# Serving one more 1000-row table by one-hot look-up in the first batch group only, with its gather kept for the later groups

A Trainium2 kernel in raw Bass, reviewed for correctness before it was run.

## The reference

~~~python
import numpy as np
import jax
import jax.numpy as jnp
def _softmax(x, axis=-1):
    return jax.nn.softmax(x, axis=axis)
def _gelu(x):
    return jax.nn.gelu(x, approximate=True)
def _silu(x):
    return jax.nn.silu(x)
def _sigmoid(x):
    return jax.nn.sigmoid(x)
def _layernorm(x, axis=-1, eps=1e-05):
    m = jnp.mean(x, axis=axis, keepdims=True)
    v = jnp.var(x, axis=axis, keepdims=True)
    return (x - m) / jnp.sqrt(v + eps)
def _scatter_add(tgt, idx, src, axis=0):
    return tgt.at[idx].add(src)
def _segment_sum(src, seg, n):
    return jax.ops.segment_sum(src, seg, n)
kernel_name = 'mk_dlrm_tower_d1_rec_r8_217162'
def setup_inputs(seed: int=0):
    np.random.seed(seed)
    _w = jnp.asarray
    def _rec_inputs():
        import jax
        import jax.numpy as jnp
        _tk = jax.random.key(seed)
        ids = jnp.stack([jax.random.randint(jax.random.fold_in(_tk, 200 + f), (2048,), 0, v, jnp.int32) for f, v in enumerate([125000, 12500, 1000, 1250, 1000, 1000, 1000, 12500, 1250, 12500, 1000, 12500, 1250, 1250, 12500, 1250, 1250, 1250, 1250, 12500, 12500, 12500, 1250, 1000, 1000, 1000])], axis=1)
        tbl_0 = 0.05 * jax.random.normal(jax.random.fold_in(_tk, 500 + 0), (125000, 128), jnp.float32)
        tbl_1 = 0.05 * jax.random.normal(jax.random.fold_in(_tk, 500 + 1), (12500, 128), jnp.float32)
        tbl_2 = 0.05 * jax.random.normal(jax.random.fold_in(_tk, 500 + 2), (1000, 128), jnp.float32)
        tbl_3 = 0.05 * jax.random.normal(jax.random.fold_in(_tk, 500 + 3), (1250, 128), jnp.float32)
        tbl_4 = 0.05 * jax.random.normal(jax.random.fold_in(_tk, 500 + 4), (1000, 128), jnp.float32)
        tbl_5 = 0.05 * jax.random.normal(jax.random.fold_in(_tk, 500 + 5), (1000, 128), jnp.float32)
        tbl_6 = 0.05 * jax.random.normal(jax.random.fold_in(_tk, 500 + 6), (1000, 128), jnp.float32)
        tbl_7 = 0.05 * jax.random.normal(jax.random.fold_in(_tk, 500 + 7), (12500, 128), jnp.float32)
        tbl_8 = 0.05 * jax.random.normal(jax.random.fold_in(_tk, 500 + 8), (1250, 128), jnp.float32)
        tbl_9 = 0.05 * jax.random.normal(jax.random.fold_in(_tk, 500 + 9), (12500, 128), jnp.float32)
        tbl_10 = 0.05 * jax.random.normal(jax.random.fold_in(_tk, 500 + 10), (1000, 128), jnp.float32)
        tbl_11 = 0.05 * jax.random.normal(jax.random.fold_in(_tk, 500 + 11), (12500, 128), jnp.float32)
        tbl_12 = 0.05 * jax.random.normal(jax.random.fold_in(_tk, 500 + 12), (1250, 128), jnp.float32)
        tbl_13 = 0.05 * jax.random.normal(jax.random.fold_in(_tk, 500 + 13), (1250, 128), jnp.float32)
        tbl_14 = 0.05 * jax.random.normal(jax.random.fold_in(_tk, 500 + 14), (12500, 128), jnp.float32)
        tbl_15 = 0.05 * jax.random.normal(jax.random.fold_in(_tk, 500 + 15), (1250, 128), jnp.float32)
        tbl_16 = 0.05 * jax.random.normal(jax.random.fold_in(_tk, 500 + 16), (1250, 128), jnp.float32)
        tbl_17 = 0.05 * jax.random.normal(jax.random.fold_in(_tk, 500 + 17), (1250, 128), jnp.float32)
        tbl_18 = 0.05 * jax.random.normal(jax.random.fold_in(_tk, 500 + 18), (1250, 128), jnp.float32)
        tbl_19 = 0.05 * jax.random.normal(jax.random.fold_in(_tk, 500 + 19), (12500, 128), jnp.float32)
        tbl_20 = 0.05 * jax.random.normal(jax.random.fold_in(_tk, 500 + 20), (12500, 128), jnp.float32)
        tbl_21 = 0.05 * jax.random.normal(jax.random.fold_in(_tk, 500 + 21), (12500, 128), jnp.float32)
        tbl_22 = 0.05 * jax.random.normal(jax.random.fold_in(_tk, 500 + 22), (1250, 128), jnp.float32)
        tbl_23 = 0.05 * jax.random.normal(jax.random.fold_in(_tk, 500 + 23), (1000, 128), jnp.float32)
        tbl_24 = 0.05 * jax.random.normal(jax.random.fold_in(_tk, 500 + 24), (1000, 128), jnp.float32)
        tbl_25 = 0.05 * jax.random.normal(jax.random.fold_in(_tk, 500 + 25), (1000, 128), jnp.float32)
        _rk = jax.random.fold_in(_tk, 7)
        r_dense_features = -0.000520686 + 1.00062 * jax.random.normal(jax.random.fold_in(_rk, 101), (2048, 128), jnp.float32)
        W_top1 = 0.0405887 * jax.random.normal(jax.random.fold_in(_tk, 801), (607, 512), jnp.float32)
        W_top2 = 0.0441942 * jax.random.normal(jax.random.fold_in(_tk, 802), (512, 256), jnp.float32)
        W_top3 = 0.0625 * jax.random.normal(jax.random.fold_in(_tk, 803), (256, 1), jnp.float32)
        b_top1 = jnp.zeros((512,), jnp.float32)
        b_top2 = jnp.zeros((256,), jnp.float32)
        return (r_dense_features, ids, tbl_0, tbl_1, tbl_2, tbl_3, tbl_4, tbl_5, tbl_6, tbl_7, tbl_8, tbl_9, tbl_10, tbl_11, tbl_12, tbl_13, tbl_14, tbl_15, tbl_16, tbl_17, tbl_18, tbl_19, tbl_20, tbl_21, tbl_22, tbl_23, tbl_24, tbl_25, W_top1, b_top1, W_top2, b_top2, W_top3)
    r_dense_features, ids, tbl_0, tbl_1, tbl_2, tbl_3, tbl_4, tbl_5, tbl_6, tbl_7, tbl_8, tbl_9, tbl_10, tbl_11, tbl_12, tbl_13, tbl_14, tbl_15, tbl_16, tbl_17, tbl_18, tbl_19, tbl_20, tbl_21, tbl_22, tbl_23, tbl_24, tbl_25, W_top1, b_top1, W_top2, b_top2, W_top3 = _rec_inputs()
    def _L0_rec_setup():
        import jax, jax.numpy as jnp
        import numpy as np
        NUM_SPARSE = 26
        EMBED_DIM = 128
        BATCH = 2048
        key = jax.random.key(seed)
        k1, k2 = jax.random.split(key)
        dense_features = jax.random.normal(k1, (BATCH, EMBED_DIM), dtype=jnp.float32)
        sparse_features = jax.random.normal(k2, (BATCH, NUM_SPARSE, EMBED_DIM), dtype=jnp.float32)
        return {'dense_features': dense_features, 'sparse_features': sparse_features}
    _L0_rec_all = _L0_rec_setup()
    _L0_rec_in = {k: v for k, v in _L0_rec_all.items() if k in ()}
    del _L0_rec_all
    return {'r_dense_features': r_dense_features, 'ids': ids, 'tbl_0': tbl_0, 'tbl_1': tbl_1, 'tbl_2': tbl_2, 'tbl_3': tbl_3, 'tbl_4': tbl_4, 'tbl_5': tbl_5, 'tbl_6': tbl_6, 'tbl_7': tbl_7, 'tbl_8': tbl_8, 'tbl_9': tbl_9, 'tbl_10': tbl_10, 'tbl_11': tbl_11, 'tbl_12': tbl_12, 'tbl_13': tbl_13, 'tbl_14': tbl_14, 'tbl_15': tbl_15, 'tbl_16': tbl_16, 'tbl_17': tbl_17, 'tbl_18': tbl_18, 'tbl_19': tbl_19, 'tbl_20': tbl_20, 'tbl_21': tbl_21, 'tbl_22': tbl_22, 'tbl_23': tbl_23, 'tbl_24': tbl_24, 'tbl_25': tbl_25, 'W_top1': W_top1, 'b_top1': b_top1, 'W_top2': W_top2, 'b_top2': b_top2, 'W_top3': W_top3}
def reference(r_dense_features, ids, tbl_0, tbl_1, tbl_2, tbl_3, tbl_4, tbl_5, tbl_6, tbl_7, tbl_8, tbl_9, tbl_10, tbl_11, tbl_12, tbl_13, tbl_14, tbl_15, tbl_16, tbl_17, tbl_18, tbl_19, tbl_20, tbl_21, tbl_22, tbl_23, tbl_24, tbl_25, W_top1, b_top1, W_top2, b_top2, W_top3):
    import jax
    import jax.numpy as jnp
    def _L0_rec_ref(dense_features, sparse_features):
        import jax, jax.numpy as jnp
        import numpy as np
        NUM_SPARSE = 26
        EMBED_DIM = 128
        BATCH = 2048
        F = NUM_SPARSE + 1
        combined = jnp.concatenate([dense_features[:, None, :], sparse_features], axis=1)
        interactions = jnp.einsum('bfd,bgd->bfg', combined, combined)
        iu, ju = jnp.triu_indices(F, k=1)
        interactions_flat = interactions[:, iu, ju]
        return jnp.concatenate([dense_features, interactions_flat], axis=1)
    e = jnp.stack([tbl_0[ids[:, 0]], tbl_1[ids[:, 1]], tbl_2[ids[:, 2]], tbl_3[ids[:, 3]], tbl_4[ids[:, 4]], tbl_5[ids[:, 5]], tbl_6[ids[:, 6]], tbl_7[ids[:, 7]], tbl_8[ids[:, 8]], tbl_9[ids[:, 9]], tbl_10[ids[:, 10]], tbl_11[ids[:, 11]], tbl_12[ids[:, 12]], tbl_13[ids[:, 13]], tbl_14[ids[:, 14]], tbl_15[ids[:, 15]], tbl_16[ids[:, 16]], tbl_17[ids[:, 17]], tbl_18[ids[:, 18]], tbl_19[ids[:, 19]], tbl_20[ids[:, 20]], tbl_21[ids[:, 21]], tbl_22[ids[:, 22]], tbl_23[ids[:, 23]], tbl_24[ids[:, 24]], tbl_25[ids[:, 25]]], axis=1)
    z = _L0_rec_ref(r_dense_features, e)
    z = z.reshape(z.shape[0], -1)
    h = jnp.concatenate([z, r_dense_features], axis=1)
    h = jnp.maximum(h @ W_top1 + b_top1, 0.0)
    h = jnp.maximum(h @ W_top2 + b_top2, 0.0)
    y = h @ W_top3
    return y
_drawn_inputs = setup_inputs
def setup_inputs(seed=0):
    import zlib
    import numpy as np
    out = dict(_drawn_inputs(seed))
    spreads = {'b_top1': (0.0, 0.1), 'b_top2': (0.0, 0.1)}
    factors = {}
    for name, (base, spread) in spreads.items():
        noise = np.random.default_rng([zlib.crc32(name.encode()), seed]).standard_normal(out[name].shape)
        drawn = base * np.exp(spread * noise) if base else spread * noise
        out[name] = jnp.asarray(drawn.astype(out[name].dtype))
    for name, factor in factors.items():
        out[name] = (out[name] * factor).astype(out[name].dtype)
    return out
~~~

## The kernel before

This version passed the check below.

~~~python
import concourse.bass as bass
from concourse import mybir
from contextlib import ExitStack
BATCH = 2048
P = 128
NUM_TABLES = 26
F = NUM_TABLES + 1
FM = F - 1
PAIRS = F * FM // 2
LOOKED_UP = (4, 5, 6, 10, 23, 24)
GATHERED = tuple(f for f in range(NUM_TABLES) if f not in LOOKED_UP)
ORDER = (0,) + tuple(1 + f for f in GATHERED + LOOKED_UP)
X = len(LOOKED_UP)
NG = len(GATHERED)
ROWS = 1000
KT = 8
KP = ROWS // KT
B = 32
TILES = 4
GROUPS = BATCH // (P * TILES)
ALL_TILES = GROUPS * TILES
GS = P * TILES
QUADS = P // 4
DUO_SAMPLES = 2 * P
CHUNKS = ((0, 1, 2), (3, 4, 5))
HALF = 2
TB = 4
NB = -(-NG // TB)
BATCH_SIZES = tuple(min(TB, NG - b * TB) for b in range(NB))
QB = 4
GB = QUADS // QB
ZC = [(c, min(P, PAIRS - c)) for c in range(0, PAIRS, P)]
PAIR_AT = [sum(FM - k for k in range(i)) for i in range(F)]
H1, H2 = 512, 256
H1C, H2C = H1 // P, H2 // P
USE_DENSE = H1C
USE_L2 = USE_DENSE + 1
USE_L3 = USE_L2 + H2C
USES = USE_L3 + 1
assert USES % 2 == 0 and NB % 2 == 1 and sum(len(c) for c in CHUNKS) == X
def counts(value):
    return not isinstance(value, int) or value > 0
def dlrm_kernel(nc, dense, ids_tiles, ids_rows, gathered_tables, looked_up_tables, w1, b1, w2, b2, w3,
                identity_c, row_numbers_c, out):
    f32 = mybir.dt.float32
    f32r = mybir.dt.float32r
    i32 = mybir.dt.int32
    ALU = mybir.AluOpType
    RELU = mybir.ActivationFunctionType.Relu
    ctx = ExitStack()
    with ctx:
        def sb(name, shape, dt=f32):
            return ctx.enter_context(nc.sbuf_tensor(name, shape, dt))
        def bank(name):
            return ctx.enter_context(nc.psum_tensor(name, [P, 512], f32))
        def sem(name):
            return ctx.enter_context(nc.semaphore(name))
        identity = sb("identity", [P, P])
        row_numbers = sb("row_numbers", [KP, KT])
        indices = sb("indices", [P, TILES, NUM_TABLES], i32)
        ids = [sb(f"ids{h}", [P, HALF, DUO_SAMPLES], i32) for h in range(2)]
        rows = sb("rows", [P, 2, NG, P])
        dense_rows = sb("dense_rows", [P, 2, P])
        table_hi = sb("table_hi", [KP, X, KT * P], f32r)
        table_lo = sb("table_lo", [KP, X, KT * P], f32r)
        onehot = sb("onehot", [KP, 2, KT, DUO_SAMPLES], f32r)
        rows_t = sb("rows_t", [P, TILES, QUADS, 4, B])
        dots = sb("dots", [P, QUADS, FM])
        turned = sb("turned", [P, FM, B])
        pairs = sb("pairs", [P, PAIRS])
        pairs_t = sb("pairs_t", [P, len(ZC), GS])
        dense_t = sb("dense_t", [P, GS])
        h1_t = sb("h1_t", [P, H1C, GS])
        h2_t = sb("h2_t", [P, H2C, GS])
        w1_sb = sb("w1_sb", [P, 1 + len(ZC), H1])
        w2_sb = sb("w2_sb", [P, H1C, H2])
        w3_sb = sb("w3_sb", [P, H2C])
        b1_sb = sb("b1_sb", [P, H1C])
        b2_sb = sb("b2_sb", [P, H2C])
        y_sb = sb("y_sb", [P, ALL_TILES])
        w1_dense2 = pairs_t[:, 2, :]
        staged = [h1_t[0:KP, 0:2, :].rearrange("p c n -> p (c n)"),
                  h1_t[0:KP, 2:4, :].rearrange("p c n -> p (c n)"),
                  pairs_t[0:KP, 0:2, :].rearrange("p c n -> p (c n)")]
        STAGED = len(staged)
        transpose_banks = [bank(f"transpose_bank{i}") for i in range(2)]
        lookup_banks = [bank(f"lookup_bank{i}") for i in range(2)]
        dots_banks = [bank(f"dots_bank{i}") for i in range(2)]
        layer_banks = [bank(f"layer_bank{i}") for i in range(2)]
        identity_loaded = sem("identity_loaded")
        numbers_loaded = sem("numbers_loaded")
        weights_loaded = sem("weights_loaded")
        table_staged = [sem(f"table_staged{s}") for s in range(STAGED)]
        hi_made = sem("hi_made")
        lo_made = sem("lo_made")
        memory_cleared = sem("memory_cleared")
        dense_weights_summed = sem("dense_weights_summed")
        indices_loaded = [sem(f"indices_loaded{t}") for t in range(TILES)]
        ids_loaded = [sem(f"ids_loaded{h}") for h in range(2)]
        dense_loaded = sem("dense_loaded")
        gathers_begun = sem("gathers_begun")
        gathered = [[sem(f"gathered{s}_{b}") for b in range(NB)] for s in range(2)]
        onehot_made = sem("onehot_made")
        looked_up = sem("looked_up")
        lookup_stored = sem("lookup_stored")
        transposed = sem("transposed")
        transposed_stored = sem("transposed_stored")
        dense_stored = sem("dense_stored")
        dots_done = sem("dots_done")
        dots_stored_act = sem("dots_stored_act")
        dots_stored_dve = sem("dots_stored_dve")
        dots_turned = sem("dots_turned")
        pairs_packed = sem("pairs_packed")
        pairs_transposed = sem("pairs_transposed")
        pairs_t_stored = sem("pairs_t_stored")
        layer_done = sem("layer_done")
        layer_stored = sem("layer_stored")
        out_stored = sem("out_stored")
        def looked_up_before(g, t, k=0):
            return (g * 2 + t // 2) * X + (len(CHUNKS[0]) if t % 2 else 0) + k
        def lookup_slot(t, k):
            return looked_up_before(0, t, k) % 2
        def uses_before(g, t):
            return 2 + (g * 2 + t // 2) * USES
        SHIFTS = (-1, USES - 2)
        def after(g, t):
            return (g, t + 1) if t + 1 < TILES else (g + 1, 0)
        BESIDE = ((2, 3), (4,), (), ())
        LAST = (GROUPS - 1, TILES - 1)
        block = ctx.enter_context(nc.Block())
        @block.sync
        def _(sp):
            def load_indices(g, t):
                tile = g * TILES + t
                if counts(tile - 3):
                    sp.wait_ge(transposed, (tile - 3) * NB)
                sp.dma_start(indices[:, t, :], ids_tiles[bass.ds(tile, 1), :, :].rearrange("a p f -> p (a f)")
                             ).then_inc(indices_loaded[t], 16)
            def load_dense(g, t):
                duo = g * 2 + t // 2
                if counts(duo):
                    sp.wait_ge(dense_stored, duo)
                sp.dma_start(dense_rows[:],
                             dense[bass.ds(duo * DUO_SAMPLES, DUO_SAMPLES), :].rearrange("(t p) d -> p t d", p=P)
                             ).then_inc(dense_loaded, 16)
            def load_ids(g, t, h):
                tables = CHUNKS[t % 2][h * HALF:(h + 1) * HALF]
                before = looked_up_before(g, t)
                made = before if h else before - len(CHUNKS[(t + 1) % 2]) + HALF
                if counts(made):
                    sp.wait_ge(onehot_made, made)
                sp.dma_start(ids[h][:, 0:len(tables), :],
                             ids_rows[tables[0]:tables[-1] + 1,
                                      bass.ds(g * GS + (t // 2) * DUO_SAMPLES, DUO_SAMPLES)]
                             .partition_broadcast(P)).then_inc(ids_loaded[h], 16)
            def load_tile(g, t):
                load_indices(g, t)
                load_ids(g, t, 0)
                load_ids(g, t, 1)
            def stage_table(x):
                s = x % STAGED
                if x >= STAGED:
                    sp.wait_ge(lo_made, x - STAGED + 1)
                full = KP // 16 * 16
                src = looked_up_tables[x].rearrange("(p k) d -> p (k d)", k=KT)
                sp.dma_start(staged[s][0:full, :], src[0:full, :]).then_inc(table_staged[s], 16)
                sp.dma_start(staged[s][full:KP, :], src[full:KP, :]).then_inc(table_staged[s], 16)
            load_indices(0, 0)
            stage_table(0)
            load_ids(0, 0, 0)
            sp.dma_start(row_numbers[:], row_numbers_c).then_inc(numbers_loaded, 16)
            stage_table(1)
            sp.dma_start(identity[:], identity_c).then_inc(identity_loaded, 16)
            load_dense(0, 0)
            stage_table(2)
            load_ids(0, 0, 1)
            stage_table(3)
            stage_table(4)
            load_indices(0, 1)
            for x in range(5, X):
                stage_table(x)
            load_ids(0, 1, 0)
            sp.dma_start(w1_sb[:, 0, :], w1[0:P, :]).then_inc(weights_loaded, 16)
            sp.dma_start(w1_dense2, w1[P:2 * P, :]).then_inc(weights_loaded, 16)
            for c, (at, n) in enumerate(ZC):
                sp.dma_start(w1_sb[0:n, 1 + c, :], w1[2 * P + at:2 * P + at + n, :]).then_inc(weights_loaded, 16)
            sp.dma_start(w2_sb[:], w2.rearrange("(c p) n -> p c n", p=P)).then_inc(weights_loaded, 16)
            sp.dma_start(w3_sb[:], w3).then_inc(weights_loaded, 16)
            sp.dma_start(b1_sb[:], b1).then_inc(weights_loaded, 16)
            sp.dma_start(b2_sb[:], b2).then_inc(weights_loaded, 16)
            load_indices(0, 2)
            load_ids(0, 1, 1)
            load_ids(0, 2, 0)
            load_ids(0, 2, 1)
            load_dense(0, 2)
            load_tile(0, 3)
            with sp.Fori(1, GROUPS) as g:
                for t in range(TILES):
                    load_tile(g, t)
                    if t % 2 == 0:
                        load_dense(g, t)
        WEIGHT_LOADS = 2 + len(ZC) + 4
        @block.gpsimd
        def _(pool):
            def gather_tile(g, t):
                tile = g * TILES + t
                pool.wait_ge(indices_loaded[t], (g + 1) * 16)
                if counts(tile - 1):
                    pool.wait_ge(transposed, (tile - 1) * NB)
                pool.sem_inc(gathers_begun, 1)
                for n, f in enumerate(GATHERED):
                    nc.gpsimd.indirect_dma_start(
                        rows[:, t % 2, n, :], None, gathered_tables[n],
                        bass.IndirectOffsetOnAxis(indices[:, t, f:f + 1], 0)
                    ).then_inc(gathered[t % 2][n // TB], 16)
            for t in range(TILES):
                gather_tile(0, t)
            with pool.Fori(1, GROUPS) as g:
                for t in range(TILES):
                    gather_tile(g, t)
        @block.tensor
        def _(pe):
            def transpose_pairs(g, t, stored, bank=0):
                tile = g * TILES + t
                pe.wait_ge(pairs_packed, tile + 1)
                pe.wait_ge(transposed_stored, stored)
                for c, (at, n) in enumerate(ZC):
                    last = nc.tensor.transpose(transpose_banks[bank][0:n, c * P:(c + 1) * P],
                                               pairs[:, at:at + n], identity[:])
                last.then_inc(pairs_transposed, 1)
            def transpose_features(g, t, b, bank=None):
                tile = g * TILES + t
                if b == 0:
                    if counts(tile):
                        pe.wait_ge(transposed_stored, tile * NB)
                elif b == 1:
                    if counts(tile - 1):
                        pe.wait_ge(pairs_t_stored, tile - 1)
                else:
                    pe.wait_ge(transposed_stored, tile * NB + b - (bank is None))
                pe.wait_ge(gathered[t % 2][b], (g * 2 + t // 2 + 1) * 16 * BATCH_SIZES[b])
                into = transpose_banks[(b + 1) % 2 if bank is None else bank]
                for i in range(BATCH_SIZES[b]):
                    last = nc.tensor.transpose(into[:, i * P:(i + 1) * P], rows[:, t % 2, b * TB + i, :],
                                               identity[:])
                last.then_inc(transposed, 1)
            def transpose_dense(duo, bank):
                pe.wait_ge(dense_loaded, (duo + 1) * 16)
                for t in range(2):
                    last = nc.tensor.transpose(layer_banks[bank][:, t * P:(t + 1) * P], dense_rows[:, t, :],
                                               identity[:])
                last.then_inc(layer_done, 1)
            def look_up(g, t, k):
                x = CHUNKS[t % 2][k]
                before = looked_up_before(g, t, k)
                pe.wait_ge(onehot_made, before + 1)
                if counts(before - 1):
                    pe.wait_ge(lookup_stored, before - 1)
                s = lookup_slot(t, k)
                if isinstance(before, int) and before < X:
                    pe.wait_ge(lo_made, x + 1)
                for n in range(KT):
                    for half in (table_hi, table_lo):
                        last = nc.tensor.matmul(lookup_banks[s][:, 0:DUO_SAMPLES],
                                                half[:, x, n * P:(n + 1) * P], onehot[:, s, n, :],
                                                start=(n == 0 and half is table_hi),
                                                stop=(n == KT - 1 and half is table_lo))
                last.then_inc(looked_up, 1)
            def dot_products(g, t):
                tile = g * TILES + t
                pe.wait_ge(transposed_stored, (tile + 1) * NB)
                pe.wait_ge(dense_stored, g * 2 + t // 2 + 1)
                pe.wait_ge(lookup_stored, (g * 2 + t // 2 + 1) * X)
                for i in range(GB):
                    if counts(tile * GB + i - 1):
                        pe.wait_ge(dots_stored_act, tile * GB + i - 1)
                        pe.wait_ge(dots_stored_dve, tile * GB + i - 1)
                    for b in range(QB):
                        quad = rows_t[:, t, i * QB + b, :, :]
                        last = nc.tensor.matmul(dots_banks[i % 2][0:3 * B + FM, b * 4 * FM:(b + 1) * 4 * FM],
                                                quad.rearrange("p j f -> p (j f)")[:, 1:1 + 3 * B + FM],
                                                quad[:, :, 0:FM], start=True, stop=True)
                    last.then_inc(dots_done, 1)
            def step(g, t):
                transpose_features(g, t, 0)
                transpose_features(g, t, 1)
                for k in range(len(CHUNKS[(t + 1) % 2])):
                    look_up(*after(g, t), k)
                    for b in BESIDE[k]:
                        transpose_features(g, t, b)
            def layer_1(g, t, outputs, n=DUO_SAMPLES, shift=0):
                before = uses_before(g, t)
                at = t * P
                for m in outputs:
                    pe.wait_ge(layer_stored, before + shift + m - 1)
                    into = layer_banks[(shift + m) % 2][:, 0:n]
                    nc.tensor.matmul(into, w1_sb[:, 0, m * P:(m + 1) * P], dense_t[:, at:at + n],
                                     start=True, stop=False)
                    for c, (_, k) in enumerate(ZC):
                        last = nc.tensor.matmul(into, w1_sb[0:k, 1 + c, m * P:(m + 1) * P],
                                                pairs_t[0:k, c, at:at + n], start=False,
                                                stop=(c == len(ZC) - 1))
                    last.then_inc(layer_done, 1)
            def layer_2(g, t, n=DUO_SAMPLES, shift=0, dense=True):
                before, first = uses_before(g, t), shift + USE_L2 - (not dense)
                at = t * P
                pe.wait_ge(layer_stored, before + shift + H1C)
                for m in range(H2C):
                    pe.wait_ge(layer_stored, before + first + m - 1)
                    into = layer_banks[(first + m) % 2][:, 0:n]
                    for c in range(H1C):
                        last = nc.tensor.matmul(into, w2_sb[:, c, m * P:(m + 1) * P], h1_t[:, c, at:at + n],
                                                start=(c == 0), stop=(c == H1C - 1))
                    last.then_inc(layer_done, 1)
            def layer_3(g, t, n=DUO_SAMPLES, shift=0, dense=True):
                use = shift + USE_L3 - (not dense)
                pe.wait_ge(layer_stored, uses_before(g, t) + use)
                at = t * P
                for a in range(n // P):
                    for c in range(H2C):
                        last = nc.tensor.matmul(layer_banks[use % 2][:, a:a + 1],
                                                h2_t[:, c, at + a * P:at + (a + 1) * P],
                                                w3_sb[:, c:c + 1], start=(c == 0), stop=(c == H2C - 1))
                last.then_inc(layer_done, 1)
            def next_dense(g, t):
                pe.wait_ge(layer_stored, uses_before(g, t) + USE_DENSE - 1)
                transpose_dense(g * 2 + t // 2 + 2, USE_DENSE % 2)
            for k in range(len(CHUNKS[0])):
                look_up(0, 0, k)
            pe.wait_ge(identity_loaded, 16)
            transpose_dense(0, 0)
            step(0, 0)
            pe.wait_ge(memory_cleared, 2)
            dot_products(0, 0)
            step(0, 1)
            transpose_pairs(0, 0, 2 * NB - 1)
            dot_products(0, 1)
            transpose_dense(1, 1)
            step(0, 2)
            pe.wait_ge(weights_loaded, WEIGHT_LOADS * 16)
            pe.wait_ge(dense_weights_summed, 1)
            with pe.Fori(0, GROUPS - 1) as g:
                T = g * TILES
                transpose_pairs(g, 1, (T + 3) * NB - 1)
                dot_products(g, 2)
                pe.wait_ge(pairs_t_stored, T + 2)
                layer_1(g, 0, range(H1C - 1))
                step(g, 3)
                layer_1(g, 0, (H1C - 1,))
                transpose_pairs(g, 2, (T + 4) * NB - 1)
                dot_products(g, 3)
                next_dense(g, 0)
                layer_2(g, 0)
                step(g + 1, 0)
                layer_3(g, 0)
                transpose_pairs(g, 3, (T + 5) * NB - 1)
                dot_products(g + 1, 0)
                pe.wait_ge(pairs_t_stored, T + 4)
                layer_1(g, 2, range(H1C - 1))
                step(g + 1, 1)
                layer_1(g, 2, (H1C - 1,))
                transpose_pairs(g + 1, 0, (T + 6) * NB - 1)
                dot_products(g + 1, 1)
                next_dense(g, 2)
                layer_2(g, 2)
                step(g + 1, 2)
                layer_3(g, 2)
            g, t = LAST
            batches_before = (ALL_TILES - 1) * NB
            transpose_pairs(g, 1, batches_before - 1)
            dot_products(g, 2)
            transpose_features(g, t, 0)
            transpose_features(g, t, 1)
            pe.wait_ge(pairs_t_stored, ALL_TILES - 2)
            layer_1(g, 0, range(H1C))
            transpose_features(g, t, 2)
            layer_2(g, 0, dense=False)
            transpose_features(g, t, 3)
            layer_3(g, 0, dense=False)
            transpose_pairs(g, 2, batches_before + NB - 2, bank=1)
            transpose_features(g, t, NB - 1, bank=0)
            pe.wait_ge(pairs_t_stored, ALL_TILES - 1)
            layer_1(g, 2, (0, 1), n=P, shift=SHIFTS[0])
            dot_products(g, t)
            layer_1(g, 2, (2, 3), n=P, shift=SHIFTS[0])
            layer_2(g, 2, n=P, shift=SHIFTS[0], dense=False)
            layer_3(g, 2, n=P, shift=SHIFTS[0], dense=False)
            transpose_pairs(g, t, ALL_TILES * NB, bank=1)
            pe.wait_ge(pairs_t_stored, ALL_TILES)
            layer_1(g, t, range(H1C), n=P, shift=SHIFTS[1])
            layer_2(g, t, n=P, shift=SHIFTS[1], dense=False)
            layer_3(g, t, n=P, shift=SHIFTS[1], dense=False)
        ACT_BLOCKS = ((0, 1, 2), (0, 1))
        DVE_BLOCKS = ((3,), (2, 3))
        def dots_block(i, j):
            return dots_banks[i % 2][B * j:B * j + FM, 0:QB * 4 * FM].rearrange(
                "p (b j f) -> p b j f", j=4, f=FM)[:, :, j, :]
        @block.scalar
        def _(act):
            def store_look_up(g, t, k):
                s = lookup_slot(t, k)
                act.wait_ge(looked_up, looked_up_before(g, t, k) + 1)
                pair = rows_t[:, t - t % 2:t - t % 2 + 2, :, :, 1 + NG + CHUNKS[t % 2][k]]
                nc.scalar.copy(pair.rearrange("p a q j -> p a j q"),
                               lookup_banks[s][:, 0:DUO_SAMPLES].rearrange("p (a j q) -> p a j q", a=2, j=4)
                               ).then_inc(lookup_stored, 1)
            def store_features(g, t, b, bank=None):
                into = transpose_banks[(b + 1) % 2 if bank is None else bank]
                act.wait_ge(transposed, (g * TILES + t) * NB + b + 1)
                at, n = 1 + b * TB, BATCH_SIZES[b]
                nc.scalar.copy(rows_t[:, t, :, :, at:at + n].rearrange("p q j f -> p f j q"),
                               into[:, 0:n * P].rearrange("p (f j q) -> p f j q", f=n, j=4)
                               ).then_inc(transposed_stored, 1)
            def store_dense(t, use, bank):
                act.wait_ge(layer_done, use + 1)
                src = layer_banks[bank][:, 0:DUO_SAMPLES]
                nc.scalar.copy(rows_t[:, t:t + 2, :, :, 0].rearrange("p t q j -> p t j q"),
                               src.rearrange("p (t j q) -> p t j q", t=2, j=4)).then_inc(dense_stored, 1)
                nc.scalar.copy(dense_t[:, t * P:t * P + DUO_SAMPLES], src).then_inc(layer_stored, 1)
            def step(g, t):
                store_features(g, t, 0)
                store_features(g, t, 1)
                for k in range(len(CHUNKS[(t + 1) % 2])):
                    store_look_up(*after(g, t), k)
                    for b in BESIDE[k]:
                        store_features(g, t, b)
            def store_dots(g, t):
                tile = g * TILES + t
                if counts(tile):
                    act.wait_ge(dots_turned, tile)
                for i in range(GB):
                    act.wait_ge(dots_done, tile * GB + i + 1)
                    for j in ACT_BLOCKS[i % 2]:
                        last = nc.scalar.copy(dots[B * j:B * j + FM, i * QB:(i + 1) * QB, :], dots_block(i, j))
                    last.then_inc(dots_stored_act, 1)
            def store_layer_1(g, t, outputs, n=DUO_SAMPLES, shift=0):
                before = uses_before(g, t)
                at = t * P
                for m in outputs:
                    act.wait_ge(layer_done, before + shift + m + 1)
                    nc.scalar.activation(h1_t[:, m, at:at + n], layer_banks[(shift + m) % 2][:, 0:n], RELU,
                                         bias=b1_sb[:, m:m + 1]).then_inc(layer_stored, 1)
            def store_layer_2(g, t, n=DUO_SAMPLES, shift=0, dense=True):
                before, first = uses_before(g, t), shift + USE_L2 - (not dense)
                at = t * P
                for m in range(H2C):
                    act.wait_ge(layer_done, before + first + m + 1)
                    nc.scalar.activation(h2_t[:, m, at:at + n], layer_banks[(first + m) % 2][:, 0:n],
                                         RELU, bias=b2_sb[:, m:m + 1]).then_inc(layer_stored, 1)
            def store_layer_3(g, t, n=DUO_SAMPLES, shift=0, dense=True):
                use, tiles = shift + USE_L3 - (not dense), n // P
                act.wait_ge(layer_done, uses_before(g, t) + use + 1)
                nc.scalar.copy(y_sb[:, bass.ds(g * TILES + t, tiles)], layer_banks[use % 2][:, 0:tiles]
                               ).then_inc(layer_stored, 1)
            def store_next_dense(g, t):
                store_dense(t, uses_before(g, t) + USE_DENSE, USE_DENSE % 2)
            for x in range(X):
                act.wait_ge(table_staged[x % STAGED], (x // STAGED + 1) * 32)
                nc.scalar.copy(table_hi[:, x, :], staged[x % STAGED]).then_inc(hi_made, 1)
                if x >= 3:
                    store_look_up(0, 0, x - 3)
            store_dense(0, use=0, bank=0)
            step(0, 0)
            act.wait_ge(memory_cleared, 2)
            store_dots(0, 0)
            step(0, 1)
            store_dots(0, 1)
            store_dense(2, use=1, bank=1)
            step(0, 2)
            act.wait_ge(weights_loaded, WEIGHT_LOADS * 16)
            with act.Fori(0, GROUPS - 1) as g:
                store_dots(g, 2)
                store_layer_1(g, 0, range(H1C - 1))
                step(g, 3)
                store_layer_1(g, 0, (H1C - 1,))
                store_dots(g, 3)
                store_next_dense(g, 0)
                store_layer_2(g, 0)
                step(g + 1, 0)
                store_layer_3(g, 0)
                store_dots(g + 1, 0)
                store_layer_1(g, 2, range(H1C - 1))
                step(g + 1, 1)
                store_layer_1(g, 2, (H1C - 1,))
                store_dots(g + 1, 1)
                store_next_dense(g, 2)
                store_layer_2(g, 2)
                step(g + 1, 2)
                store_layer_3(g, 2)
            g, t = LAST
            store_dots(g, 2)
            store_features(g, t, 0)
            store_features(g, t, 1)
            store_layer_1(g, 0, range(H1C))
            store_features(g, t, 2)
            store_layer_2(g, 0, dense=False)
            store_features(g, t, 3)
            store_layer_3(g, 0, dense=False)
            store_features(g, t, NB - 1, bank=0)
            store_layer_1(g, 2, (0, 1), n=P, shift=SHIFTS[0])
            store_dots(g, t)
            store_layer_1(g, 2, (2, 3), n=P, shift=SHIFTS[0])
            store_layer_2(g, 2, n=P, shift=SHIFTS[0], dense=False)
            store_layer_3(g, 2, n=P, shift=SHIFTS[0], dense=False)
            store_layer_1(g, t, range(H1C), n=P, shift=SHIFTS[1])
            store_layer_2(g, t, n=P, shift=SHIFTS[1], dense=False)
            store_layer_3(g, t, n=P, shift=SHIFTS[1], dense=False)
            act.wait_ge(layer_stored, uses_before(g, t) + SHIFTS[1] + USE_L3)
            act.dma_start(out, y_sb[:]).then_inc(out_stored, 16)
            act.wait_ge(out_stored, 16)
        @block.vector
        def _(dve):
            def start_onehot(g, t, k):
                h = k // HALF
                before = looked_up_before(g, t, k)
                dve.wait_ge(ids_loaded[h], (g * TILES + t + 1) * 16)
                if counts(before - 1):
                    dve.wait_ge(looked_up, before - 1)
            def make_onehot(t, k, n):
                return nc.vector.tensor_scalar(onehot[:, lookup_slot(t, k), n, :],
                                               ids[k // HALF][0:KP, k % HALF, :],
                                               row_numbers[:, n:n + 1], None, ALU.is_equal)
            def whole_onehot(g, t, k):
                start_onehot(g, t, k)
                for n in range(KT):
                    last = make_onehot(t, k, n)
                last.then_inc(onehot_made, 1)
            def store_dots(g, t, i):
                tile = g * TILES + t
                dve.wait_ge(dots_done, tile * GB + i + 1)
                for j in DVE_BLOCKS[i % 2]:
                    last = nc.vector.tensor_copy(dots[B * j:B * j + FM, i * QB:(i + 1) * QB, :], dots_block(i, j))
                last.then_inc(dots_stored_dve, 1)
            def turn_dots(g, t):
                tile = g * TILES + t
                dve.wait_ge(dots_stored_act, (tile + 1) * GB)
                dve.wait_ge(dots_stored_dve, (tile + 1) * GB)
                nc.vector.transpose(turned[:, :, :], dots[:, :, :].rearrange("p q i -> p i q")
                                    ).then_inc(dots_turned, 1)
            def pack_pairs(g, t, features):
                tile = g * TILES + t
                if features[0] == 0:
                    dve.wait_ge(dots_turned, tile + 1)
                    if counts(tile):
                        dve.wait_ge(pairs_transposed, tile)
                for i in features:
                    last = nc.vector.tensor_copy(pairs[:, PAIR_AT[i]:PAIR_AT[i + 1]], turned[:, i, i:FM])
                if features[-1] == FM - 1:
                    last.then_inc(pairs_packed, 1)
            def store_pairs_t(g, t, bank=0):
                tile = g * TILES + t
                dve.wait_ge(pairs_transposed, tile + 1)
                for c in range(0, len(ZC), 2):
                    n = ZC[c][1]
                    cs = min(2, len(ZC) - c)
                    last = nc.vector.tensor_copy(
                        pairs_t[0:n, c:c + cs, t * P:(t + 1) * P],
                        transpose_banks[bank][0:n, c * P:(c + cs) * P].rearrange("p (c s) -> p c s", c=cs))
                last.then_inc(pairs_t_stored, 1)
            def step(g, t, dots_of, pairs_of=None, look_ups=True):
                ahead = after(g, t)
                parts = iter([(k, n) for k in range(2) for n in range(KT)] if look_ups else ())
                def some_onehots(count):
                    for _, (k, n) in zip(range(count), parts):
                        if n == 0:
                            start_onehot(*ahead, k)
                        last = make_onehot(ahead[1], k, n)
                        if n == KT - 1:
                            last.then_inc(onehot_made, 1)
                some_onehots(4)
                if pairs_of is not None:
                    store_pairs_t(*pairs_of)
                for i in range(GB):
                    store_dots(*dots_of, i)
                    some_onehots(2 - i % 2)
                turn_dots(*dots_of)
                pack_pairs(*dots_of, range(FM // 2))
                if look_ups:
                    for k in range(2, len(CHUNKS[(t + 1) % 2])):
                        whole_onehot(*ahead, k)
                pack_pairs(*dots_of, range(FM // 2, FM))
            nc.vector.memset(dots[:], 0.0).then_inc(memory_cleared, 1)
            nc.vector.memset(rows_t[:, :, :, :, F:B], 0.0).then_inc(memory_cleared, 1)
            dve.wait_ge(numbers_loaded, 16)
            def make_lo(x):
                dve.wait_ge(table_staged[x % STAGED], (x // STAGED + 1) * 32)
                dve.wait_ge(hi_made, x + 1)
                nc.vector.tensor_tensor(table_lo[:, x, :], staged[x % STAGED], table_hi[:, x, :].bitcast(f32),
                                        ALU.subtract).then_inc(lo_made, 1)
            for t, chunk in enumerate(CHUNKS):
                for k, x in enumerate(chunk):
                    make_lo(x)
                    whole_onehot(0, t, k)
            dve.wait_ge(weights_loaded, WEIGHT_LOADS * 16)
            nc.vector.tensor_tensor(w1_sb[:, 0, :], w1_sb[:, 0, :], w1_dense2, ALU.add
                                    ).then_inc(dense_weights_summed, 1)
            step(0, 1, (0, 0))
            step(0, 2, (0, 1), (0, 0))
            with dve.Fori(0, GROUPS - 1) as g:
                step(g, 3, (g, 2), (g, 1))
                step(g + 1, 0, (g, 3), (g, 2))
                step(g + 1, 1, (g + 1, 0), (g, 3))
                step(g + 1, 2, (g + 1, 1), (g + 1, 0))
            g, t = LAST
            step(g, t, (g, 2), (g, 1), look_ups=False)
            store_pairs_t(g, 2, bank=1)
            for i in range(GB):
                store_dots(g, t, i)
            turn_dots(g, t)
            pack_pairs(g, t, range(FM))
            store_pairs_t(g, t, bank=1)
def kernel(**inputs):
    import numpy as np
    import concourse.bacc as bacc
    from concourse.bass_utils import run_bass_kernel_spmd
    def pair_row(i, j):
        a, b = sorted((ORDER[i], ORDER[j]))
        return P + a * (F - 1) - a * (a - 1) // 2 + b - a - 1
    w1_rows = list(range(P)) + list(range(P + PAIRS, P + PAIRS + P))
    w1_rows += [pair_row(i, j) for i in range(F) for j in range(i + 1, F)]
    ids = np.asarray(inputs["ids"])
    arrays = {
        "dense": np.asarray(inputs["r_dense_features"]),
        "ids_tiles": ids.reshape(BATCH // P, P, NUM_TABLES),
        "ids_rows": ids.T[list(LOOKED_UP)],
        "w1": np.asarray(inputs["W_top1"])[w1_rows],
        "b1": np.asarray(inputs["b_top1"]).reshape(H1C, P).T,
        "w2": np.asarray(inputs["W_top2"]),
        "b2": np.asarray(inputs["b_top2"]).reshape(H2C, P).T,
        "w3": np.asarray(inputs["W_top3"]).reshape(H2C, P).T,
        "identity": np.eye(P, dtype=np.float32),
        "row_numbers": np.arange(ROWS, dtype=np.float32).reshape(KP, KT),
    }
    for f in range(NUM_TABLES):
        arrays[f"tbl_{f}"] = np.asarray(inputs[f"tbl_{f}"])
    arrays = {f"in_{k}": np.ascontiguousarray(a) for k, a in arrays.items()}
    nc = bacc.Bacc("TRN2", target_bir_lowering=False, num_devices=1)
    ap = {k[3:]: nc.dram_tensor(k, a.shape, mybir.dt.from_np(a.dtype), kind="ExternalInput").ap()
          for k, a in arrays.items()}
    out = nc.dram_tensor("out", [P, ALL_TILES], mybir.dt.float32, kind="ExternalOutput").ap()
    dlrm_kernel(nc, ap["dense"], ap["ids_tiles"], ap["ids_rows"], [ap[f"tbl_{f}"] for f in GATHERED],
                [ap[f"tbl_{f}"] for f in LOOKED_UP], ap["w1"], ap["b1"], ap["w2"], ap["b2"], ap["w3"],
                ap["identity"], ap["row_numbers"], out)
    result = run_bass_kernel_spmd(nc, [arrays], core_ids=[0])
    return result.results[0]["out"].T.reshape(BATCH, 1)
~~~

## The change

The indirect gathers on the Pool queue set the pace while the pipeline fills, so the first group should issue fewer of them. Table 2 joins the looked-up tables as `EARLY`. In group 0 it is fetched by a one-hot matmul as a fourth look-up of each even chunk, and in later groups it is gathered as the last feature of the last batch. Helpers such as `chunk`, `looked_up_before`, `gathered_features` and `batch_gathered` give every engine the right tables, slots and semaphore counts for the first group and for the rest.

~~~diff
--- before.py
+++ after.py
@@ -6,11 +6,12 @@
 NUM_TABLES = 26
 F = NUM_TABLES + 1
 FM = F - 1
 PAIRS = F * FM // 2
-LOOKED_UP = (4, 5, 6, 10, 23, 24)
-GATHERED = tuple(f for f in range(NUM_TABLES) if f not in LOOKED_UP)
-ORDER = (0,) + tuple(1 + f for f in GATHERED + LOOKED_UP)
+LOOKED_UP = (2, 4, 5, 6, 10, 23, 24)
+EARLY = LOOKED_UP[0]
+GATHERED = tuple(f for f in range(NUM_TABLES) if f not in LOOKED_UP) + (EARLY,)
+ORDER = (0,) + tuple(1 + f for f in GATHERED + LOOKED_UP[1:])
 X = len(LOOKED_UP)
 NG = len(GATHERED)
 ROWS = 1000
 KT = 8
@@ -21,13 +22,14 @@
 ALL_TILES = GROUPS * TILES
 GS = P * TILES
 QUADS = P // 4
 DUO_SAMPLES = 2 * P
-CHUNKS = ((0, 1, 2), (3, 4, 5))
+FIRST_CHUNKS = ((0, 1, 2, 3), (4, 5, 6))
+CHUNKS = ((1, 2, 3), (4, 5, 6))
+LOOK_UPS = sum(len(c) for c in CHUNKS)
 HALF = 2
 TB = 4
-NB = -(-NG // TB)
-BATCH_SIZES = tuple(min(TB, NG - b * TB) for b in range(NB))
+NB = NG // TB
 QB = 4
 GB = QUADS // QB
 ZC = [(c, min(P, PAIRS - c)) for c in range(0, PAIRS, P)]
 PAIR_AT = [sum(FM - k for k in range(i)) for i in range(F)]
@@ -36,9 +38,9 @@
 USE_DENSE = H1C
 USE_L2 = USE_DENSE + 1
 USE_L3 = USE_L2 + H2C
 USES = USE_L3 + 1
-assert USES % 2 == 0 and NB % 2 == 1 and sum(len(c) for c in CHUNKS) == X
+assert USES % 2 == 0 and NG % TB == 0 and NB % 2 == 1 and X - LOOK_UPS == 1
 def counts(value):
     return not isinstance(value, int) or value > 0
 def dlrm_kernel(nc, dense, ids_tiles, ids_rows, gathered_tables, looked_up_tables, w1, b1, w2, b2, w3,
                 identity_c, row_numbers_c, out):
@@ -115,12 +117,22 @@
         pairs_t_stored = sem("pairs_t_stored")
         layer_done = sem("layer_done")
         layer_stored = sem("layer_stored")
         out_stored = sem("out_stored")
+        def first_group(g):
+            return isinstance(g, int) and g == 0
+        def chunk(g, t):
+            return (FIRST_CHUNKS if first_group(g) else CHUNKS)[t % 2]
         def looked_up_before(g, t, k=0):
-            return (g * 2 + t // 2) * X + (len(CHUNKS[0]) if t % 2 else 0) + k
-        def lookup_slot(t, k):
-            return looked_up_before(0, t, k) % 2
+            before = t // 2 * X if first_group(g) else (g * 2 + t // 2) * LOOK_UPS + 2 * (X - LOOK_UPS)
+            return before + (len(chunk(g, 0)) if t % 2 else 0) + k
+        def lookup_slot(g, t, k):
+            return looked_up_before(0 if first_group(g) else 1, t, k) % 2
+        def gathered_features(g, b):
+            return TB - (first_group(g) and b == NB - 1)
+        def batch_gathered(g, t, b):
+            missing = 2 if b == NB - 1 and not first_group(g) else 0
+            return ((g * 2 + t // 2 + 1) * gathered_features(g, b) - missing) * 16
         def uses_before(g, t):
             return 2 + (g * 2 + t // 2) * USES
         SHIFTS = (-1, USES - 2)
         def after(g, t):
@@ -143,11 +155,11 @@
                 sp.dma_start(dense_rows[:],
                              dense[bass.ds(duo * DUO_SAMPLES, DUO_SAMPLES), :].rearrange("(t p) d -> p t d", p=P)
                              ).then_inc(dense_loaded, 16)
             def load_ids(g, t, h):
-                tables = CHUNKS[t % 2][h * HALF:(h + 1) * HALF]
+                tables = chunk(g, t)[h * HALF:(h + 1) * HALF]
                 before = looked_up_before(g, t)
-                made = before if h else before - len(CHUNKS[(t + 1) % 2]) + HALF
+                made = before if h else before - len(chunk(g, t + 1)) + HALF
                 if counts(made):
                     sp.wait_ge(onehot_made, made)
                 sp.dma_start(ids[h][:, 0:len(tables), :],
                              ids_rows[tables[0]:tables[-1] + 1,
@@ -207,9 +219,9 @@
                 pool.wait_ge(indices_loaded[t], (g + 1) * 16)
                 if counts(tile - 1):
                     pool.wait_ge(transposed, (tile - 1) * NB)
                 pool.sem_inc(gathers_begun, 1)
-                for n, f in enumerate(GATHERED):
+                for n, f in enumerate(GATHERED[:-1] if first_group(g) else GATHERED):
                     nc.gpsimd.indirect_dma_start(
                         rows[:, t % 2, n, :], None, gathered_tables[n],
                         bass.IndirectOffsetOnAxis(indices[:, t, f:f + 1], 0)
                     ).then_inc(gathered[t % 2][n // TB], 16)
@@ -237,11 +249,11 @@
                     if counts(tile - 1):
                         pe.wait_ge(pairs_t_stored, tile - 1)
                 else:
                     pe.wait_ge(transposed_stored, tile * NB + b - (bank is None))
-                pe.wait_ge(gathered[t % 2][b], (g * 2 + t // 2 + 1) * 16 * BATCH_SIZES[b])
+                pe.wait_ge(gathered[t % 2][b], batch_gathered(g, t, b))
                 into = transpose_banks[(b + 1) % 2 if bank is None else bank]
-                for i in range(BATCH_SIZES[b]):
+                for i in range(gathered_features(g, b)):
                     last = nc.tensor.transpose(into[:, i * P:(i + 1) * P], rows[:, t % 2, b * TB + i, :],
                                                identity[:])
                 last.then_inc(transposed, 1)
             def transpose_dense(duo, bank):
@@ -250,14 +262,14 @@
                     last = nc.tensor.transpose(layer_banks[bank][:, t * P:(t + 1) * P], dense_rows[:, t, :],
                                                identity[:])
                 last.then_inc(layer_done, 1)
             def look_up(g, t, k):
-                x = CHUNKS[t % 2][k]
+                x = chunk(g, t)[k]
                 before = looked_up_before(g, t, k)
                 pe.wait_ge(onehot_made, before + 1)
                 if counts(before - 1):
                     pe.wait_ge(lookup_stored, before - 1)
-                s = lookup_slot(t, k)
+                s = lookup_slot(g, t, k)
                 if isinstance(before, int) and before < X:
                     pe.wait_ge(lo_made, x + 1)
                 for n in range(KT):
                     for half in (table_hi, table_lo):
@@ -269,9 +281,9 @@
             def dot_products(g, t):
                 tile = g * TILES + t
                 pe.wait_ge(transposed_stored, (tile + 1) * NB)
                 pe.wait_ge(dense_stored, g * 2 + t // 2 + 1)
-                pe.wait_ge(lookup_stored, (g * 2 + t // 2 + 1) * X)
+                pe.wait_ge(lookup_stored, looked_up_before(g, t | 1, len(chunk(g, 1))))
                 for i in range(GB):
                     if counts(tile * GB + i - 1):
                         pe.wait_ge(dots_stored_act, tile * GB + i - 1)
                         pe.wait_ge(dots_stored_dve, tile * GB + i - 1)
@@ -283,9 +295,9 @@
                     last.then_inc(dots_done, 1)
             def step(g, t):
                 transpose_features(g, t, 0)
                 transpose_features(g, t, 1)
-                for k in range(len(CHUNKS[(t + 1) % 2])):
+                for k in range(len(chunk(*after(g, t)))):
                     look_up(*after(g, t), k)
                     for b in BESIDE[k]:
                         transpose_features(g, t, b)
             def layer_1(g, t, outputs, n=DUO_SAMPLES, shift=0):
@@ -324,9 +336,9 @@
                 last.then_inc(layer_done, 1)
             def next_dense(g, t):
                 pe.wait_ge(layer_stored, uses_before(g, t) + USE_DENSE - 1)
                 transpose_dense(g * 2 + t // 2 + 2, USE_DENSE % 2)
-            for k in range(len(CHUNKS[0])):
+            for k in range(len(FIRST_CHUNKS[0])):
                 look_up(0, 0, k)
             pe.wait_ge(identity_loaded, 16)
             transpose_dense(0, 0)
             step(0, 0)
@@ -397,18 +409,18 @@
                 "p (b j f) -> p b j f", j=4, f=FM)[:, :, j, :]
         @block.scalar
         def _(act):
             def store_look_up(g, t, k):
-                s = lookup_slot(t, k)
+                s = lookup_slot(g, t, k)
                 act.wait_ge(looked_up, looked_up_before(g, t, k) + 1)
-                pair = rows_t[:, t - t % 2:t - t % 2 + 2, :, :, 1 + NG + CHUNKS[t % 2][k]]
+                pair = rows_t[:, t - t % 2:t - t % 2 + 2, :, :, NG + chunk(g, t)[k]]
                 nc.scalar.copy(pair.rearrange("p a q j -> p a j q"),
                                lookup_banks[s][:, 0:DUO_SAMPLES].rearrange("p (a j q) -> p a j q", a=2, j=4)
                                ).then_inc(lookup_stored, 1)
             def store_features(g, t, b, bank=None):
                 into = transpose_banks[(b + 1) % 2 if bank is None else bank]
                 act.wait_ge(transposed, (g * TILES + t) * NB + b + 1)
-                at, n = 1 + b * TB, BATCH_SIZES[b]
+                at, n = 1 + b * TB, gathered_features(g, b)
                 nc.scalar.copy(rows_t[:, t, :, :, at:at + n].rearrange("p q j f -> p f j q"),
                                into[:, 0:n * P].rearrange("p (f j q) -> p f j q", f=n, j=4)
                                ).then_inc(transposed_stored, 1)
             def store_dense(t, use, bank):
@@ -419,9 +431,9 @@
                 nc.scalar.copy(dense_t[:, t * P:t * P + DUO_SAMPLES], src).then_inc(layer_stored, 1)
             def step(g, t):
                 store_features(g, t, 0)
                 store_features(g, t, 1)
-                for k in range(len(CHUNKS[(t + 1) % 2])):
+                for k in range(len(chunk(*after(g, t)))):
                     store_look_up(*after(g, t), k)
                     for b in BESIDE[k]:
                         store_features(g, t, b)
             def store_dots(g, t):
@@ -515,16 +527,16 @@
                 before = looked_up_before(g, t, k)
                 dve.wait_ge(ids_loaded[h], (g * TILES + t + 1) * 16)
                 if counts(before - 1):
                     dve.wait_ge(looked_up, before - 1)
-            def make_onehot(t, k, n):
-                return nc.vector.tensor_scalar(onehot[:, lookup_slot(t, k), n, :],
+            def make_onehot(g, t, k, n):
+                return nc.vector.tensor_scalar(onehot[:, lookup_slot(g, t, k), n, :],
                                                ids[k // HALF][0:KP, k % HALF, :],
                                                row_numbers[:, n:n + 1], None, ALU.is_equal)
             def whole_onehot(g, t, k):
                 start_onehot(g, t, k)
                 for n in range(KT):
-                    last = make_onehot(t, k, n)
+                    last = make_onehot(g, t, k, n)
                 last.then_inc(onehot_made, 1)
             def store_dots(g, t, i):
                 tile = g * TILES + t
                 dve.wait_ge(dots_done, tile * GB + i + 1)
@@ -563,9 +575,9 @@
                 def some_onehots(count):
                     for _, (k, n) in zip(range(count), parts):
                         if n == 0:
                             start_onehot(*ahead, k)
-                        last = make_onehot(ahead[1], k, n)
+                        last = make_onehot(*ahead, k, n)
                         if n == KT - 1:
                             last.then_inc(onehot_made, 1)
                 some_onehots(4)
                 if pairs_of is not None:
@@ -575,9 +587,9 @@
                     some_onehots(2 - i % 2)
                 turn_dots(*dots_of)
                 pack_pairs(*dots_of, range(FM // 2))
                 if look_ups:
-                    for k in range(2, len(CHUNKS[(t + 1) % 2])):
+                    for k in range(2, len(chunk(*ahead))):
                         whole_onehot(*ahead, k)
                 pack_pairs(*dots_of, range(FM // 2, FM))
             nc.vector.memset(dots[:], 0.0).then_inc(memory_cleared, 1)
             nc.vector.memset(rows_t[:, :, :, :, F:B], 0.0).then_inc(memory_cleared, 1)
@@ -586,10 +598,10 @@
                 dve.wait_ge(table_staged[x % STAGED], (x // STAGED + 1) * 32)
                 dve.wait_ge(hi_made, x + 1)
                 nc.vector.tensor_tensor(table_lo[:, x, :], staged[x % STAGED], table_hi[:, x, :].bitcast(f32),
                                         ALU.subtract).then_inc(lo_made, 1)
-            for t, chunk in enumerate(CHUNKS):
-                for k, x in enumerate(chunk):
+            for t in range(2):
+                for k, x in enumerate(chunk(0, t)):
                     make_lo(x)
                     whole_onehot(0, t, k)
             dve.wait_ge(weights_loaded, WEIGHT_LOADS * 16)
             nc.vector.tensor_tensor(w1_sb[:, 0, :], w1_sb[:, 0, :], w1_dense2, ALU.add
~~~

## The check

The check is the build for the chip, then a run in the instruction-level simulator with its race detector on. The run must end, and the outputs must be finite and agree with the reference within bounds. The ways it can end:

A. it passes
B. a data race: two accesses to the same memory (SBUF, PSUM or DRAM) that nothing orders, a PSUM bank conflict among them
C. a semaphore race: a wait that different increments can meet, or an increment or clear that is not ordered with a wait and can change what the wait sees
D. deadlock or hang: instructions wait on each other for ever, whether the build finds the cycle, the simulator stops, or the run times out
E. NaN or inf turns up in an output or on the way
F. wrong values: finite, but they differ from the reference by more than the check allows
G. a read of memory that was never written or still holds another tile's data, or an access out of bounds
H. the build refuses the kernel: no space, an operand or instruction that the hardware rules do not allow, or a check of the builder such as low-precision accumulation
I. the chip stops the program with an error

## The review, before the run

**Layout and space: safe.** `ORDER` has 1 + 20 + 6 = 27 entries. Look-up x lands in column `NG + x`, so table 2 lands in column 20, its gathered position, and x = 1..6 land in 21..26. Table 2 has 1000 rows, as the one-hot needs. `table_hi` and `table_lo` grow to 28672 bytes per partition each. The SBUF total is about 206.8 kB per partition, against the roughly 208 KiB (213 kB) that the Trainium skill's SBUF page calls usable.

**Look-up counts: safe.** Group 0 makes 7 + 7 look-ups. The general formula gives 14 at (1,0), and 14 for the wait in `dot_products(g, 2)` when the loop's g is 0. Slot parity holds, since 14 and 12 are both even. `load_ids` waits for `onehot_made` at 2, 4, 6, 7, 9, 11 and then 13, which fit chunks of 4, 3, 4, 3.

**Start-up: no cycle found.** `stage_table(6)` waits for `lo_made` 4. ACT makes `table_hi` 3..6 interleaved with exactly four `store_look_up(0, 0, x - 3)`. DVE's one-hot (0,0,3) needs `looked_up` 2, which PE reaches without it. `BESIDE` has four entries. Buffer `staged[0]` is used a third time, and PE's `lo_made` 7 wait precedes any layer-1 output into `h1_t`.

**Onehot parts: safe.** `some_onehots` still hands out 4 + 12 = 16 parts. `whole_onehot` covers k = 2, 3 for (0,2).

**Gather counts: the waits are met.** Semaphore `gathered[1][4]` receives 3 × 16 from each of tiles 1 and 3 of group 0, so 96. The general formula `((g * 2 + t // 2 + 1) * 4 - 2) * 16` also gives 96 at g = 0, t = 3. At (1,0) it gives 160, which is 6 + 4 gathers.

**Least trusted: tile 3 of group 0.**
- `first_group(g)` is `isinstance(g, int) and g == 0`.
- PE and ACT run tiles 0..2 of group 0 with the Python integer 0. Tile 3 is `step(g, 3)` inside `with pe.Fori(0, GROUPS - 1) as g` and its ACT twin. There g is a loop value, so `first_group` is false on every trip, including the one where it equals 0.
- Pool runs all four tiles of group 0 with the integer 0. `GATHERED[:-1]` therefore skips n = 19 for tile 3 too.
- On the first trip `gathered_features(g, 4)` is 4. The wait for 96 passes, and PE transposes `rows[:, 1, 16..19, :]`.
- `rows[:, 1, 19, :]` was not written by tile 1 or tile 3, and no memset covers `rows`. Its first write is the gather of tile 5, which waits for `transposed` 20 and so comes after this read. No race is reported.
- ACT's `store_features(g, 3, 4)` then copies n = 4 columns, 17..20, into `rows_t[:, 3]`. Column 20 held the correct table-2 look-up, stored earlier by `store_look_up(0, 2, 0)` in `step(0, 1)`. It is replaced by the transpose of unwritten memory.

The simulator fills unwritten memory with NaN. The NaN passes through the PE transpose, the ACT copy and `dot_products(g, 3)`. It then enters every pair containing feature 20, `pairs_t` and all of layer 1 for batch rows 384..511. The semaphore arithmetic allows for the missing gathers; the operand ranges do not. The root cause is a read of unwritten SBUF. Since the simulator fills such memory with NaN, the likely symptom is a non-finite value; an explicit uninitialised-read refusal is the close alternative.

**Numerics elsewhere: safe.** The hi/lo split and layer arithmetic are unchanged.

Chances: A 4%, B 2%, C 1%, D 2%, E 50%, F 4%, G 35%, H 1%, I 1%.

Forecast: E

## The result

The version produced NaN or inf.

~~~text
NonfiniteError: transpose_bank1 has 16384 nan elements, 25%
~~~

## The repair

A later version passed the same check. Against the failing version:

~~~diff
--- before.py
+++ after.py
@@ -127,11 +127,13 @@
             return before + (len(chunk(g, 0)) if t % 2 else 0) + k
         def lookup_slot(g, t, k):
             return looked_up_before(0 if first_group(g) else 1, t, k) % 2
-        def gathered_features(g, b):
-            return TB - (first_group(g) and b == NB - 1)
+        def tables_to_gather(g, t):
+            return GATHERED[:-1] if first_group(g) and t < TILES - 1 else GATHERED
+        def batch_size(g, t, b):
+            return min(TB, len(tables_to_gather(g, t)) - b * TB)
         def batch_gathered(g, t, b):
-            missing = 2 if b == NB - 1 and not first_group(g) else 0
-            return ((g * 2 + t // 2 + 1) * gathered_features(g, b) - missing) * 16
+            without = 2 - t % 2 if b == NB - 1 and batch_size(g, t, b) == TB else 0
+            return ((g * 2 + t // 2 + 1) * batch_size(g, t, b) - without) * 16
         def uses_before(g, t):
             return 2 + (g * 2 + t // 2) * USES
         SHIFTS = (-1, USES - 2)
@@ -220,7 +222,7 @@
                 if counts(tile - 1):
                     pool.wait_ge(transposed, (tile - 1) * NB)
                 pool.sem_inc(gathers_begun, 1)
-                for n, f in enumerate(GATHERED[:-1] if first_group(g) else GATHERED):
+                for n, f in enumerate(tables_to_gather(g, t)):
                     nc.gpsimd.indirect_dma_start(
                         rows[:, t % 2, n, :], None, gathered_tables[n],
                         bass.IndirectOffsetOnAxis(indices[:, t, f:f + 1], 0)
@@ -252,7 +254,7 @@
                     pe.wait_ge(transposed_stored, tile * NB + b - (bank is None))
                 pe.wait_ge(gathered[t % 2][b], batch_gathered(g, t, b))
                 into = transpose_banks[(b + 1) % 2 if bank is None else bank]
-                for i in range(gathered_features(g, b)):
+                for i in range(batch_size(g, t, b)):
                     last = nc.tensor.transpose(into[:, i * P:(i + 1) * P], rows[:, t % 2, b * TB + i, :],
                                                identity[:])
                 last.then_inc(transposed, 1)
@@ -419,7 +421,7 @@
             def store_features(g, t, b, bank=None):
                 into = transpose_banks[(b + 1) % 2 if bank is None else bank]
                 act.wait_ge(transposed, (g * TILES + t) * NB + b + 1)
-                at, n = 1 + b * TB, gathered_features(g, b)
+                at, n = 1 + b * TB, batch_size(g, t, b)
                 nc.scalar.copy(rows_t[:, t, :, :, at:at + n].rearrange("p q j f -> p f j q"),
                                into[:, 0:n * P].rearrange("p (f j q) -> p f j q", f=n, j=4)
                                ).then_inc(transposed_stored, 1)
~~~

## Which parts matter

Each of these was run through the same check:

- the repair without its part at lines 223 to 223 (from `for n, f in enumerate(GATHERED[:-1] if first_group(g) else GATHERED):`) of the failing version: deadlocked ("DeadlockException: Deadlock detected! / simulate(): machine quiescent with 16 timeline(s) still parked — deadlock: /   core 0 I-1431: parked on DeviceAcquire { device: Engine { engine: PE, component: WAIT_STAGE }, role: OTHER, parts: DeviceParts { mask: 65535, mode: 0 } }")

## Why

**The fault.** Pool runs tile 3 of group 0 under a different kind of `g` from PE and ACT, and the helper that decides how many features to fetch depends on that kind.

`first_group` is `isinstance(g, int) and g == 0`. Pool runs all four tiles of group 0 in a Python loop, `gather_tile(0, t)`. It therefore takes `GATHERED[:-1] if first_group(g) else GATHERED` as 19 tables for tile 3 as well.

PE and ACT run only tiles 0 to 2 with the integer 0. Their tile 3 is `step(g, 3)` inside `Fori(0, GROUPS - 1)`. There `g` is a loop value, so `first_group` is false on every trip, the first included, and `gathered_features(g, 4)` is 4.

**Order of events on the first trip.**
1. `gathered[1][4]` has received 3 × 16 from tile 1 and 3 × 16 from tile 3, which is 96.
2. PE waits for `((0 + 1 + 1) * 4 - 2) * 16` = 96 and passes.
3. PE transposes `rows[:, 1, 16..19, :]` into bank `(4 + 1) % 2` = 1. Slot 19 has never been written, because its first write is the gather of tile 5.
4. The simulator's NaN fill comes out as one 128 × 128 block. That is 16384 of the bank's 128 × 512 elements, or 25%, as in `transpose_bank1 has 16384 nan elements, 25%`.

The `missing` term made the semaphore count agree with the short gather, so the wait gave no protection.

**The repair.** `tables_to_gather` shortens the list only for `first_group(g) and t < TILES - 1`. Pool with (0, 3) and PE and ACT with (loop value, 3) now both get all 20 tables. Slot 19 is written before it is read.

The wait moves with it. For odd tiles whose last batch is full `without` is 2 − 1 = 1, so the first trip waits for (2 × 4 − 1) × 16 = 112. That equals 48 from tile 1 plus 64 from tile 3. Even tiles of the later groups keep 2 missing gathers, as before.

This cures the fault. Column 20 of tile 3 is still filled first by the look-up and then overwritten by ACT, but now with the gathered rows of the same table.

**Which lines matter.** The run without the Pool line decides: it deadlocked.
- On the first trip PE waits in `step(g, 3)`, batch 4, for 112, while tile 3 supplies only enough for 96.
- The next increments of that semaphore come from Pool's tile 5, which stands later in Pool's code. Tile 5 first waits for `transposed` at 4 × 5 = 20.
- The twentieth increment is the batch that PE is waiting to start.

So the Pool line and the new count in `batch_gathered` belong together. The new count without the Pool line hangs, as shown. The Pool line with the old count was not run; its wait for 96 could be met with one gather of the batch still outstanding.

The edits in `transpose_features` and `store_features` only follow the helper's new name and argument. For PE and ACT `batch_size` gives 3 for the last batch of tiles 0 to 2 of group 0 and 4 elsewhere, the same ranges as before.

**Not settled.** The message names neither the instruction nor the trip. Those come from the bank, the block size and the counts above.

## On a chip

Yes, by the code: PE would transpose whatever bytes happen to lie in `rows[:, 1, 19, :]`, and ACT would copy them over the correct looked-up column, so every interaction with table 2 in batch rows 384 to 511 would be computed from those bytes. Nothing shown says what those SBUF bytes would hold, so the result could be finite, with no NaN to point at the fault.

## The review in hindsight

The review found the fault and chose the right letter. The deciding step was asking what `first_group(g)` returns for each engine at tile 3: "PE and ACT run tiles 0..2 of group 0 with the Python integer 0. Tile 3 is `step(g, 3)` inside `with pe.Fori(0, GROUPS - 1) as g`", against "Pool runs all four tiles of group 0 with the integer 0".

It also did not stop at the semaphore arithmetic. It saw that 96 against 96 is met and still checked the operand range, where slot 19 has no writer before the read.

It followed the NaN through the ACT copy, `dot_products(g, 3)` and layer 1. The tool reported it already in `transpose_bank1`, so that later path is not shown by the run. The review did not work out the block size, 16384 elements in the bank of batch 4, which is the figure in the message. Its split between E and G was a fair hedge about which checker speaks first.

## What to carry to other kernels

When a helper tests `isinstance(g, int)` to treat the first group specially, list for every engine which trips are unrolled with a Python integer and which run inside a device loop. Engines that peel a different number of trips can disagree at the boundary. A wait count that matches the increments shows at most that the gathers which were issued have landed, so check separately that every slot the instruction reads has a writer ordered before the read. Change the producer's list and the consumer's count together: here the new count with the old gather list deadlocked.
